# A change to a kernel

A Trainium2 kernel in raw Bass. Each change is traced through the code before it is run; then its result is given, and at the end why.

## The inputs

From the reference program:

~~~python
kernel_name = 'mk_vit_tower_d1_tok_img512_r4_ce720e'
~~~

The reference program's inputs, by name, type and shape:

~~~text
x: float32 [32, 3, 64, 64]
L0_tok_W: float32 [128, 768]
L0_tok_b: float32 [128]
L0_attn_L_param: float32 [128, 64]
L0_attn_P_left: float32 [128, 64, 2]
L0_attn_P_right: float32 [128, 2, 64]
L0_attn_B: float32 [128, 64]
L0_attn_C: float32 [128, 64]
L0_attn_D: float32 [128]
L0_attn_log_dt: float32 [128, 1]
L0_ffn_input_patterns: float32 [512, 128]
L0_ffn_process_input_weights: float32 [256, 512]
L0_ffn_process_values: float32 [256, 64]
L0_ffn_output_input_weights: float32 [512, 64]
L0_ffn_output_patterns: float32 [512, 128]
~~~

## The kernel

This version passes the check below. Parts that the changes do not touch are left out, as marked.

~~~python
import concourse.bass as bass
from concourse import mybir
from contextlib import ExitStack
FP32 = mybir.dt.float32
ALU = mybir.AluOpType
ACT = mybir.ActivationFunctionType
AX = mybir.AxisListType
P = 128
BATCH = 32
PATCHES = 16
TOK = BATCH * PATCHES
TILES = TOK // P
IMGS = P // PATCHES
KC = 6
XG = 3
STATE = 64
TAPS = PATCHES
HALF = TAPS // 2
N_IN, N_PROC, N_OUT, D_PV = 512, 256, 512, 64
K_IN, K_PROC, K_OUT = 64, 128, 64
EPS = 1e-5
GAUSS_MEAN = 0.3989
DENSITY_OUT = 0.2059
AIM_OUT, AIM_PROC = 53, 114
START_OUT = (2.95, 3.1)
STEP_OUT, STEP_PROC = 0.9, 0.85
TINY = 1e-30
PARTS = 8
RANKS = (24, 32, 24)
COUNTS = (3, 2, 3)
LOW = -3.0e38
PICKED = -1.0e38
C_L, C_PL, C_PR, C_B, C_C = 0, STATE, 3 * STATE, 5 * STATE, 6 * STATE
C_D, C_DT = 7 * STATE, 7 * STATE + 1
C_TB = C_DT + 1
SSM_COLS = 7 * STATE + 3
NORM1_AT = (1, 3)
DVE_DIAG = 12
WARM_LAYER = (22, 8, 12, 8, 8, 10, 12)
FIRST_TAPS = 4
WARM = 10
class Layer:
    def __init__(self, sem, run):
        self.picked_in = sem(f"{run}_picked_in")
        self.picked_in_t = sem(f"{run}_picked_in_t")
        self.in_t = sem(f"{run}_in_t")
        self.z_proc = sem(f"{run}_z_proc")
        self.a_proc = sem(f"{run}_a_proc")
        self.top_proc = sem(f"{run}_top_proc")
        self.neg_max = sem(f"{run}_neg_max")
        self.exp_proc = sem(f"{run}_exp_proc")
        self.weights = sem(f"{run}_weights")
        self.inv_sum = sem(f"{run}_inv_sum")
        self.weights_t = sem(f"{run}_weights_t")
        self.w_t = sem(f"{run}_w_t")
        self.agg = sem(f"{run}_agg")
        self.agg_sb = sem(f"{run}_agg_sb")
        self.z_out = sem(f"{run}_z_out")
        self.a_out = sem(f"{run}_a_out")
        self.picked_out = sem(f"{run}_picked_out")
        self.picked_out_t = sem(f"{run}_picked_out_t")
        self.out_t = sem(f"{run}_out_t")
        self.y = sem(f"{run}_y")
        self.result = sem(f"{run}_result")
        self.stored = sem(f"{run}_stored")
def build(nc, x_t, w_t, ssm, ip_t, piw_t, pv, oiw_t, op, out):
    ctx = ExitStack()
    with ctx:
        def sb(name, shape, dtype=FP32):
            return ctx.enter_context(nc.sbuf_tensor(name, shape, dtype))
        def pb(name, shape):
            return ctx.enter_context(nc.psum_tensor(name, shape, FP32))
        def sem(name):
            return ctx.enter_context(nc.semaphore(name))
        xt = sb("xt", [P, 2 * XG, KC // XG, 2 * P])
        wt = sb("wt", [P, KC, P])
        par = sb("par", [P, SSM_COLS])
        ipt = sb("ipt", [P, N_IN])
        piwt = sb("piwt", [P, N_IN // P, N_PROC])
        pvs = sb("pvs", [P, N_PROC // P, D_PV])
        oiwt = sb("oiwt", [D_PV, N_OUT])
# ... lines 82 to 109 left out
        half_bdot = sb("half_bdot", [P, 2])
        wdot = sb("wdot", [P, 2])
        udot = sb("udot", [P, 2])
        decayed_x = sb("decayed_x", [P, STATE])
        decayed_y = sb("decayed_y", [P, STATE])
        half_x = sb("half_x", [P, STATE])
        half_y = sb("half_y", [P, STATE])
        states = sb("states", [P, HALF, STATE])
        adjoint = sb("adjoint", [P, 2, STATE])
        cs = sb("cs", [P, HALF, STATE])
        csum = sb("csum", [P, STATE])
        taps = sb("taps", [P, TAPS])
        tap0 = sb("tap0", [P, 1])
        tap_diag = sb("tap_diag", [P, TAPS, P])
        h_t = sb("h_t", [P, TOK])
        hsq, var1, rstd1 = (sb(name, [P, TILES]) for name in ("hsq", "var1", "rstd1"))
        stats = sb("stats", [P, TILES, 6])
        mv = sb("mv", [P, TILES, 2])
        norm_junk = sb("norm_junk", [P, TILES, P])
        gelu_junk = sb("gelu_junk", [P, 1])
        vare = sb("vare", [P, TILES])
        rstd = sb("rstd", [P, TILES])
        xn = sb("xn", [P, TILES, P])
        xn_t = sb("xn_t", [P, TOK])
        h2_t = sb("h2_t", [P, TOK])
        ipc = sb("ipc", [P, N_IN])
        g1 = sb("g1", [P, TILES, N_IN])
        g2 = sb("g2", [P, TILES, N_PROC])
        g3 = sb("g3", [P, TILES, N_OUT])
        e2 = sb("e2", [P, TILES, N_PROC])
        r1 = sb("r1", [P, TILES, N_IN])
        rt = sb("rt", [P, 2, N_IN])
        rt3 = sb("rt3", [P, N_OUT // P, TOK])
        p2 = sb("p2", [P, TILES, N_PROC])
        top8 = sb("top8", [P, TILES, 8])
        neg_max = sb("neg_max", [P, TILES])
        sum_p = sb("sum_p", [P, TILES])
        inv_sum = sb("inv_sum", [P, TILES])
        agg_t = sb("agg_t", [D_PV, TILES, P])
        o_sb = sb("o_sb", [P, TOK])
        gsum = sb("gsum", [P, 3 * TILES])
        guess = sb("guess", [P, 2, 3 * TILES])
        counted = sb("counted", [P, 3 * TILES, 3])
        slope = sb("slope", [P, 3 * TILES])
        base = sb("base", [P, 3 * TILES])
        start = sb("start", [P, 2, 3 * TILES])
        sign_out = sb("sign_out", [P, 2, N_IN])
        above_out = sb("above_out", [P, N_IN])
        below = sb("below", [P, TILES, N_IN])
        cands = [sb(f"cand{s}", [P, TILES, 8 * PARTS]) for s in range(3)]
        cand_left = [sb(f"cand_left{r}", [P, TILES, 8 * PARTS]) for r in range(max(RANKS) // 8 - 1)]
        ranked = sb("ranked", [P, 3 * TILES, 1 + max(RANKS)])
        last8 = sb("last8", [P, 3 * TILES])
        rank = sb("rank", [P, 3 * TILES])
        thr = sb("thr", [P, 3 * TILES])
        after = sb("after", [P, 3 * TILES])
        pick_a = sb("pick_a", [P, TILES, max(RANKS)])
        pick_b = sb("pick_b", [P, TILES, max(RANKS)])
        side2 = sb("side2", [P, TILES, N_PROC])
        equal2 = sb("equal2", [P, TILES, N_PROC])
        order2 = sb("order2", [P, TILES, N_PROC])
        mask2 = sb("mask2", [P, TILES, N_PROC])
        sides2 = sb("sides2", [P, TILES])
# ... lines 173 to 177 left out
        redo = sb("redo", [1, 1], mybir.dt.int32)
        left = sb("left", [P, N_IN])
        v8 = sb("v8", [P, 8])
        ps_h = pb("ps_h", [P, TOK])
        ps_c = pb("ps_c", [P, TOK])
        ps_t = [pb(f"ps_t{i}", [P, 4, P]) for i in range(2)]
        ps_z = [pb(f"ps_z{i}", [P, N_IN]) for i in range(2)]
        ps_q = [pb(f"ps_q{i}", [P, 2 * N_PROC]) for i in range(2)]
        ps_a = [ps_h, ps_z[1]]
# ... lines 187 to 193 left out
        s_exp = sem("s_exp")
        s_dve = sem("s_dve")
        s_pool = sem("s_pool")
        s_state = sem("s_state")
        s_adjoint = sem("s_adjoint")
        s_ig = sem("s_ig")
        s_y = sem("s_y")
        s_decayed_x = sem("s_decayed_x")
        s_decayed_y = sem("s_decayed_y")
        s_cs = sem("s_cs")
        s_tap = sem("s_tap")
        s_late_tap = sem("s_late_tap")
        s_diag = sem("s_diag")
        s_late_diag = sem("s_late_diag")
        s_opened = sem("s_opened")
        s_warm, s_warmed = sem("s_warm"), sem("s_warmed")
        s_h = sem("s_h")
        s_ht = sem("s_ht")
        s_htok = sem("s_htok")
        s_hsq, s_std1 = sem("s_hsq"), sem("s_std1")
        s_ipc_z, s_ipc = sem("s_ipc_z"), sem("s_ipc")
        s_var, s_rstd = sem("s_var"), sem("s_rstd")
        s_xn, s_xnp, s_xnt = sem("s_xn"), sem("s_xnp"), sem("s_xnt")
        s_conv = sem("s_conv")
        s_h2 = sem("s_h2")
        s_h2tok = sem("s_h2tok")
        s_z1, s_g1 = sem("s_z1"), sem("s_g1")
        s_guess = [[sem(f"s_guess{s}{n}") for n in range(3)] for s in range(3)]
        s_started = sem("s_started")
        s_rank = sem("s_rank")
        s_below = sem("s_below")
        s_thr = sem("s_thr")
        s_side = sem("s_side")
        s_dve_count = [sem(f"s_dve_count{n}") for n in range(3)]
        s_count = [[sem(f"s_count{s}{n}") for n in range(3)] for s in range(3)]
        s_bad = sem("s_bad")
        s_nbad = sem("s_nbad")
        s_redo = sem("s_redo")
        fast, general = Layer(sem, "fast"), Layer(sem, "general")
        STEP = (STEP_OUT, STEP_PROC, STEP_OUT)
        WIDTH = (N_IN, N_PROC, N_OUT)
        PAIRS = ((0, 1), (2, 3))
        NORM2 = ((0,), (1,), (2, 3))
        def on_dve(s, t):
            return s == 0 and t == 0
        def guess_at(s, n, t):
            j = s * TILES + t
            return guess[:, n, j:j + 1] if n < COUNTS[s] - 1 else ranked[:, j, 0:1]
        def count_there(eng, s, n, t):
            if on_dve(s, t):
                eng.wait_ge(s_dve_count[n], 1)
            else:
                eng.wait_ge(s_count[s][n], t + (s > 0))
        vr = par[:, C_PR:C_PR + 2 * STATE].rearrange("p (i n) -> p i n", i=2)
        pl = par[:, C_PL:C_PL + 2 * STATE].rearrange("p (i n) -> p i n", i=2)
        block = ctx.enter_context(nc.Block())
        @block.sync
        def _(sp):
            sp.dma_start(par[:, :], ssm).then_inc(s_par, 16)
            for c in range(2 * XG):
                sp.dma_start(xt[:, c, :, :], x_t[c]).then_inc(s_x[c], 16)
            sp.dma_start(ipt[:, :], ip_t).then_inc(s_ip, 16)
            sp.dma_start(piwt[:, :, :], piw_t).then_inc(s_piw, 16)
# ... lines 257 to 259 left out
            def store(run):
                for tiles in ((0, 1), (2,), (3,)):
                    tokens = slice(tiles[0] * P, (tiles[-1] + 1) * P)
                    sp.wait_ge(run.result, tiles[-1] + 1)
                    sp.dma_start(out[:, tokens], o_sb[:, tokens]).then_inc(run.stored, 16)
                sp.wait_ge(run.stored, 48)
# ... lines 266 to 270 left out
        def _(pool):
            G = nc.gpsimd
# ... lines 273 to 277 left out
            G.iota(iota[:, :], pattern=[[1, max(RANKS)]], base=0, channel_multiplier=0,
                   allow_small_or_imprecise_dtypes=True).then_inc(s_const, 1)
            pool.wait_ge(s_zeroed, 1)
            G.affine_select(out=ident[:, :], in_=ident[:, :], compare_op=ALU.not_equal, fill=1.0,
                            base=0, pattern=[[-1, P]], channel_multiplier=1).then_inc(s_const, 1)
            pool.wait_ge(s_const, 5)
            G.tensor_scalar(centre[:, :], ident[:, :], -1.0 / P, None, ALU.add).then_inc(s_const, 1)
            def norm1_std(n):
                rows = slice(2 * n, 2 * n + 2)
                pool.wait_ge(s_hsq, 2 * n + 2)
                G.tensor_scalar(var1[:, rows], hsq[:, rows], 1.0 / P, EPS, ALU.mult, ALU.add).then_inc(s_pool, 1)
                pool.wait_ge(s_pool, n + 1)
                G.tensor_tensor(rstd1[:, rows], var1[:, rows], minus_half[:, 0:2], ALU.pow).then_inc(s_std1, 1)
            pool.wait_ge(s_ig, 2)
            for i in range(2):
                G.tensor_tensor(yv[:, i, :], vr[:, i, :], ig[:, :], ALU.mult).then_inc(s_y, 1)
            G.tensor_tensor(a_diag[:, :], g_minus[:, :], ig[:, :], ALU.mult).then_inc(s_y, 1)
            pool.wait_ge(s_y, 3)
            G.tensor_tensor(decayed_y[:, :], a_diag[:, :], par[:, C_C:C_C + STATE], ALU.mult).then_inc(s_decayed_y, 1)
            for k in range(HALF):
                pool.wait_ge(s_state, k + 1)
                if k < HALF - 1:
                    G.tensor_tensor(decayed_x[:, :], a_diag[:, :], states[:, k, :], ALU.mult).then_inc(s_decayed_x, 1)
                if k:
                    pool.wait_ge(s_adjoint, k)
                    G.tensor_tensor(decayed_y[:, :], a_diag[:, :], adjoint[:, (k - 1) % 2, :],
                                    ALU.mult).then_inc(s_decayed_y, 1)
                G.tensor_tensor(cs[:, k, :], par[:, C_C:C_C + STATE], states[:, k, :], ALU.mult).then_inc(s_cs, 1)
                if k in NORM1_AT:
                    norm1_std(NORM1_AT.index(k))
            def norm2_std(tiles):
                rows = slice(tiles[0], tiles[-1] + 1)
                pool.wait_ge(s_var, tiles[-1] + 1)
                G.tensor_tensor(rstd[:, rows], vare[:, rows], minus_half[:, 0:len(tiles)],
                                ALU.pow).then_inc(s_rstd, len(tiles))
            def prepare(s, t):
                j = s * TILES + t
                width, density, aim = WIDTH[s], (0.3989 if s == 1 else DENSITY_OUT), (AIM_PROC if s == 1 else AIM_OUT)
                rate = STEP[s] / (2.0 * width * GAUSS_MEAN * width * density)
                mixed = any(on_dve(s, other) for other in PAIRS[t // 2])
                if on_dve(s, t):
                    tiles, factor, shift = slice(j, j + 1), 2 * rate, -2 * aim * rate
                elif mixed:
                    tiles, factor, shift = slice(j, j + 1), -rate, (width - 2 * aim) * rate
                else:
                    tiles, factor, shift = slice(j, j + 2), -rate, (width - 2 * aim) * rate
                G.tensor_scalar(slope[:, tiles], gsum[:, tiles], factor, 0.0, ALU.mult, ALU.add).then_inc(s_pool, 1)
                G.tensor_scalar(base[:, tiles], gsum[:, tiles], shift, 0.0, ALU.mult, ALU.add).then_inc(s_pool, 1)
            starts = [0]
            def first_guess(s, a_done, pair):
                for t in pair:
                    pool.wait_ge(a_done, t + 1)
                    if s != 1:
                        j = s * TILES + t
                        G.tensor_scalar(guess[:, 0, j:j + 1], gsum[:, j:j + 1], START_OUT[s // 2] / WIDTH[s], 0.0,
                                        ALU.mult, ALU.add).then_inc(s_guess[s][0], 1)
                    if on_dve(s, pair[0]) or t == pair[1]:
                        prepare(s, t if on_dve(s, pair[0]) else pair[0])
                    if on_dve(s, t):
                        norm2_std(NORM2[2])
                pool.wait_ge(s_pool, 4 + 2 * (2 * s + pair[0] // 2 + 1))
            def begin_at(s, n, tiles):
                rows = slice(s * TILES + tiles[0], s * TILES + tiles[-1] + 1)
                pool.wait_ge(s_guess[s][n], tiles[-1] + 1)
                G.tensor_tensor(start[:, n, rows], base[:, rows], guess[:, n, rows], ALU.add).then_inc(s_started, 1)
                starts[0] += 1
            def correct(s, n, pair):
                apart = on_dve(s, pair[0])
                if s == 1:
                    begin = base
                else:
                    begin = start[:, n, :]
                    if not apart:
                        begin_at(s, n, pair)
                for t in pair:
                    if apart:
                        begin_at(s, n, (t,))
                    if s != 1:
                        pool.wait_ge(s_started, starts[0])
                    j = s * TILES + t
                    count_there(pool, s, n, t)
                    G.tensor_scalar(guess_at(s, n + 1, t), counted[:, j, n:n + 1], slope[:, j:j + 1],
                                    begin[:, j:j + 1], ALU.mult, ALU.add).then_inc(s_guess[s][n + 1], 1)
                    if s == 1:
                        pool.wait_ge(s_guess[s][n + 1], 2 * t + 1)
                        G.tensor_scalar(guess_at(s, n + 1, t), guess_at(s, n + 1, t), TINY, None,
                                        ALU.max).then_inc(s_guess[s][n + 1], 1)
            def rank_of_kth(s, pair):
                k = K_PROC if s == 1 else K_OUT
                for t in pair:
                    count_there(pool, s, COUNTS[s] - 1, t)
                for t in pair:
                    j = s * TILES + t
                    if on_dve(s, t):
                        tiles, factor, shift = slice(j, j + 1), -1.0, float(k)
                    elif on_dve(s, pair[0]):
                        tiles, factor, shift = slice(j, j + 1), 0.5, k - WIDTH[s] / 2.0
                    elif t == pair[0]:
                        tiles, factor, shift = slice(j, j + 2), 0.5, k - WIDTH[s] / 2.0
                    else:
                        continue
                    last = G.tensor_scalar(rank[:, tiles], counted[:, tiles, COUNTS[s] - 1], factor, shift, ALU.mult, ALU.add)
                last.then_inc(s_rank, 1)
            first, second = PAIRS
            norm2_std(NORM2[0])
            norm2_std(NORM2[1])
            for pair in PAIRS:
                first_guess(0, s_g1, pair)
                for n in range(2):
                    correct(0, n, pair)
                rank_of_kth(0, pair)
            t = second[1]
            G.tensor_tensor(below[:, t, :], sign_out[:, t % 2, :], g1[:, t, :], ALU.mult).then_inc(s_below, 1)
            first_guess(1, fast.a_proc, first)
            correct(1, 0, first)
            rank_of_kth(1, first)
            first_guess(1, fast.a_proc, second)
            correct(1, 0, second)
            rank_of_kth(1, second)
            for pair in PAIRS:
                first_guess(2, fast.a_out, pair)
                for n in range(2):
                    correct(2, n, pair)
                rank_of_kth(2, pair)
        @block.scalar
        def _(act):
            A = nc.scalar
            act.dma_start(wt[:, :, :], w_t).then_inc(s_w, 16)
            act.wait_ge(s_par, 16)
            A.activation(el[:, :], par[:, C_L:C_L + STATE], ACT.Exp).then_inc(s_exp, 1)
            A.activation(dt[:, :], par[:, C_DT:C_DT + 1], ACT.Exp).then_inc(s_exp, 1)
            act.wait_ge(s_const, 6)
            A.activation(gelu_junk[:, :], tiny[:, :], ACT.Gelu).then_inc(s_gelu_table, 1)
            def diagonal(k, value):
                A.activation(tap_diag[:, k, :], ident[:, :], ACT.Copy, scale=value).then_inc(s_diag, 1)
            def tap(k):
                act.wait_ge(s_cs, k + 1)
                A.activation(csum[:, :], cs[:, k, :], ACT.Identity, accum_out=taps[:, k:k + 1]).then_inc(s_tap, 1)
                value = taps[:, k:k + 1]
                if k == 0:
                    act.wait_ge(s_tap, 1)
                    A.activation(tap0[:, :], taps[:, 0:1], ACT.Identity,
                                 bias=par[:, C_D:C_D + 1]).then_inc(s_tap, 1)
                    value = tap0[:, :]
                act.wait_ge(s_tap, k + 2)
                diagonal(k, value)
            def embedded(n):
                act.wait_ge(s_h, n + 1)
                A.activation(h_t[:, n * 2 * P:(n + 1) * 2 * P], ps_a[n][:, 0:2 * P], ACT.Identity,
                             bias=par[:, C_TB:C_TB + 1]).then_inc(s_ht, 1)
            def squares(n):
                act.wait_ge(s_htok, n + 1)
                for t in PAIRS[n]:
                    A.activation(norm_junk[:, t, :], ps_t[n][:, t % 2, :], ACT.Square,
                                 accum_out=hsq[:, t:t + 1]).then_inc(s_hsq, 1)
            def normed(n):
                act.wait_ge(s_std1, n + 1)
                for t in PAIRS[n]:
                    A.activation(xn[:, t, :], ps_t[n][:, t % 2, :], ACT.Copy,
                                 scale=rstd1[:, t:t + 1]).then_inc(s_xn, 1)
            def normed_t(n):
                act.wait_ge(s_xnp, n + 1)
                A.activation(xn_t[:, n * 2 * P:(n + 1) * 2 * P], ps_q[n][:, 0:2 * P], ACT.Copy).then_inc(s_xnt, 1)
# ... lines 441 to 458 left out
            A.activation(ipc[:, :], ps_z[0][:, :], ACT.Copy).then_inc(s_ipc, 1)
            def count(s, n, t, src):
                j = s * TILES + t
                if s == 1 and n == 0:
                    at = tiny[:, 0:1]
                else:
                    act.wait_ge(s_guess[s][n], 2 * (t + 1) if s == 1 else t + 1)
                    at = guess_at(s, n, t)
                if n == 0 and t >= 2 and not on_dve(s, t - 2):
                    count_there(act, s, COUNTS[s] - 1, t - 2)
                elif n == 0 and t < 2 and s:
                    count_there(act, s - 1, COUNTS[s - 1] - 1, t + 2)
                    if s == 1:
                        act.wait_ge(s_below, 1)
                A.activation(sign_out[:, t % 2, 0:WIDTH[s]], src[:, t, :], ACT.Sign, scale=-1.0, bias=at,
                             accum_out=counted[:, j, n:n + 1]).then_inc(s_count[s][n], 1)
            def move_in(run, t):
                act.wait_ge(run.picked_in_t, t + 1)
                A.activation(rt[:, t % 2, :], ps_t[t % 2][:, :, :], ACT.Copy).then_inc(run.in_t, 1)
            def gelu_proc(run, t):
                act.wait_ge(run.z_proc, t + 1)
                j = TILES + t
                A.activation(g2[:, t, :], ps_q[t % 2][:, 0:N_PROC], ACT.Gelu,
                             accum_out=gsum[:, j:j + 1]).then_inc(run.a_proc, 1)
            def exp_proc(run, pair):
                act.wait_ge(run.top_proc, pair[1] + 1)
                rows = slice(pair[0], pair[1] + 1)
                A.mul(neg_max[:, rows], top8[:, rows, 0], -1.0).then_inc(run.neg_max, 1)
                act.wait_ge(run.neg_max, pair[0] // 2 + 1)
                for t in pair:
                    A.activation(e2[:, t, :], g2[:, t, :], ACT.Exp, bias=neg_max[:, t:t + 1]).then_inc(run.exp_proc, 1)
            def move_weights(run, t):
                act.wait_ge(run.weights_t, t + 1)
                A.activation(rt[:, t % 2, 0:N_PROC], ps_t[t % 2][:, 0:2, :], ACT.Copy).then_inc(run.w_t, 1)
            def move_agg(run, t):
                act.wait_ge(run.agg, t + 1)
                A.activation(agg_t[:, t, :], ps_q[t % 2][0:D_PV, 0:P], ACT.Copy).then_inc(run.agg_sb, 1)
            def gelu_out(run, t):
                act.wait_ge(run.z_out, t + 1)
                act.wait_ge(run.inv_sum, t + 1)
                j = 2 * TILES + t
                A.activation(g3[:, t, :], ps_z[t % 2][:, :], ACT.Gelu, scale=inv_sum[:, t:t + 1],
                             accum_out=gsum[:, j:j + 1]).then_inc(run.a_out, 1)
            def move_out(run, t):
                act.wait_ge(run.picked_out_t, t + 1)
                A.activation(rt3[:, :, t * P:(t + 1) * P], ps_t[t % 2][:, :, :], ACT.Copy).then_inc(run.out_t, 1)
            def gelu_in(t):
                act.wait_ge(s_z1, t + 1)
                act.wait_ge(s_rstd, t + 1)
                A.activation(g1[:, t, :], ps_z[t % 2][:, :], ACT.Gelu, scale=rstd[:, t:t + 1],
                             accum_out=gsum[:, t:t + 1]).then_inc(s_g1, 1)
            gelu_in(0)
            gelu_in(1)
            act.wait_ge(s_g1, 2)
            count(0, 0, 1, g1)
            gelu_in(2)
            count(0, 1, 1, g1)
            gelu_in(3)
            count(0, 2, 1, g1)
            act.wait_ge(s_g1, TILES)
            for n in range(3):
                for t in PAIRS[1]:
                    count(0, n, t, g1)
            first, second = PAIRS
            def counts(s, n, pair, src, src_ready):
                for t in pair:
                    if n == 0:
                        act.wait_ge(src_ready, t + 1)
                    count(s, n, t, src)
            def aggregate(run, pair):
                for t in pair:
                    move_weights(run, t)
                for t in pair:
                    move_agg(run, t)
                for t in pair:
                    gelu_out(run, t)
            for t in first:
                move_in(fast, t)
            def side(t):
                act.wait_ge(s_thr, t + 1)
                A.activation(side2[:, t, :], g2[:, t, :], ACT.Sign, scale=-1.0, bias=thr[:, TILES + t:TILES + t + 1],
                             accum_out=sides2[:, t:t + 1]).then_inc(s_side, 1)
            for t in first:
                gelu_proc(fast, t)
            counts(1, 0, first, g2, fast.a_proc)
            for t in second:
                move_in(fast, t)
            counts(1, 1, first, g2, fast.a_proc)
            for t in second:
                gelu_proc(fast, t)
            counts(1, 0, second, g2, fast.a_proc)
            for t in first:
                side(t)
            for pair in PAIRS:
                exp_proc(fast, pair)
            act.wait_ge(s_gelu_table, 1)
            A.activation(gelu_junk[:, :], tiny[:, :], ACT.Gelu).then_inc(s_gelu_table, 1)
            for t in first:
                move_weights(fast, t)
            counts(1, 1, second, g2, fast.a_proc)
            for t in first:
                move_agg(fast, t)
            for t in second:
                side(t)
            for t in first:
                gelu_out(fast, t)
            for n in range(2):
                counts(2, n, first, g3, fast.a_out)
            for t in second:
                move_weights(fast, t)
            counts(2, 2, first, g3, fast.a_out)
            for t in second:
                move_agg(fast, t)
            for t in second:
                gelu_out(fast, t)
            counts(2, 0, second, g3, fast.a_out)
            counts(2, 1, second, g3, fast.a_out)
            for t in first:
                move_out(fast, t)
            counts(2, 2, second, g3, fast.a_out)
            for t in second:
                move_out(fast, t)
            act.wait_ge(s_redo, 1)
            with act.If(act.value_load(redo[0:1, 0:1]) != 0):
                for pair in PAIRS:
                    for t in pair:
                        move_in(general, t)
                    for t in pair:
                        gelu_proc(general, t)
                for pair in PAIRS:
                    exp_proc(general, pair)
# ... lines 590 to 594 left out
        def _(dve):
            V = nc.vector
            steps = [0]
            def step(ins):
                ins.then_inc(s_dve, 1)
                steps[0] += 1
                return steps[0]
            def after_step(n):
                dve.wait_ge(s_dve, n)
            def dot(out_, u, v, j):
                return V.scalar_tensor_tensor(out=junk[:, j, :], in0=u, scalar=1.0, in1=v, op0=ALU.mult,
                                              op1=ALU.mult, accum_out=out_)
            dve.wait_ge(s_par, 16)
            dve.wait_ge(s_exp, 2)
            n = step(V.tensor_scalar(hdt[:, :], dt[:, :], 0.5, None, ALU.mult))
            after_step(n)
            n = step(V.tensor_scalar(g[:, :], el[:, :], hdt[:, 0:1], None, ALU.mult))
            after_step(n)
            n = step(V.tensor_scalar(g_plus[:, :], g[:, :], 1.0, None, ALU.add))
            V.tensor_scalar(g_minus[:, :], g[:, :], -1.0, 1.0, ALU.mult, ALU.add).then_inc(s_ig, 1)
            after_step(n)
# ... lines 616 to 633 left out
            n = step(V.scalar_tensor_tensor(out=det[:, 1:2], in0=one_minus[:, 0:1], scalar=one_minus[:, 3:4],
                                            in1=det[:, 0:1], op0=ALU.mult, op1=ALU.subtract))
            step(V.tensor_scalar(half_bdot[:, :], bdot[:, :], 0.5, None, ALU.mult))
            after_step(n)
            n = step(V.reciprocal(det[:, 2:3], det[:, 1:2]))
# ... lines 639 to 641 left out
            after_step(n)
            step(V.tensor_scalar(xs[:, 0, :], xu[:, 0, :], own[:, 3:4], None, ALU.mult))
            n = step(V.tensor_scalar(xs[:, 1, :], xu[:, 1, :], own[:, 0:1], None, ALU.mult))
            after_step(n - 1)
            step(V.scalar_tensor_tensor(out=xf[:, 0, :], in0=xu[:, 1, :], scalar=other[:, 2:3], in1=xs[:, 0, :],
# ... lines 647 to 653 left out
            def dots(out_, m, v, j):
                for i in range(2):
                    n = step(dot(out_[:, i:i + 1], m[:, i, :], v, j + i))
                return n
# ... lines 658 to 691 left out
            for k in range(DVE_DIAG, TAPS):
                dve.wait_ge(s_late_tap, k - HALF + 1)
                V.tensor_scalar(tap_diag[:, k, :], ident[:, :], taps[:, k:k + 1], None, ALU.mult).then_inc(s_late_diag, 1)
            dve.wait_ge(s_conv, 1)
            for tiles in NORM2:
                tokens = slice(tiles[0] * P, (tiles[-1] + 1) * P)
                V.tensor_tensor(h2_t[:, tokens], ps_c[:, tokens], h_t[:, tokens], ALU.add).then_inc(s_h2, len(tiles))
            for tiles in NORM2:
                dve.wait_ge(s_h2tok, tiles[-1] + 1)
                for t in tiles:
# ... lines 702 to 706 left out
                rows = slice(tiles[0], tiles[-1] + 1)
                V.tensor_scalar(vare[:, rows], mv[:, rows, 1], EPS, None, ALU.add).then_inc(s_var, len(tiles))
            def count_above(s, n, t, src):
                j = s * TILES + t
                dve.wait_ge(s_guess[s][n], t + 1)
                V.tensor_scalar(above_out[:, :], src[:, t, :], guess_at(s, n, t), None, ALU.is_gt, ALU.add,
                                accum_out=counted[:, j, n:n + 1]).then_inc(s_dve_count[n], 1)
            def candidates(s, pair, src, parts):
                width = WIDTH[s]
                size = width // parts
                done = {}
                cand = cands[s]
                for t in pair:
                    if s == 0 and t == TILES - 1:
                        dve.wait_ge(s_below, 1)
                        done[t] = 0
                    else:
                        dve.wait_ge(s_guess[s][COUNTS[s] - 1], 2 * (t + 1) if s == 1 else t + 1)
                        done[t] = step(V.scalar_tensor_tensor(out=below[:, t, 0:width], in0=src[:, t, :],
                                                              scalar=guess_at(s, COUNTS[s] - 1, t), in1=src[:, t, :],
                                                              op0=ALU.is_le, op1=ALU.mult))
                for t in pair:
                    if done[t]:
                        after_step(done[t])
                    for q in range(parts):
                        done[t] = step(V.max(out=cand[:, t, 8 * q:8 * q + 8],
                                             in_=below[:, t, q * size:(q + 1) * size]))
                held = {t: cand for t in pair}
                for r in range(RANKS[s] // 8):
                    for t in pair:
                        j = s * TILES + t
                        after_step(done[t])
                        done[t] = step(V.max(out=ranked[:, j, 1 + 8 * r:9 + 8 * r], in_=held[t][:, t, 0:8 * parts]))
                    if r < RANKS[s] // 8 - 1:
                        for t in pair:
                            j = s * TILES + t
                            after_step(done[t])
                            source, held[t] = held[t], cand_left[r]
                            done[t] = step(V.match_replace(out=held[t][:, t, 0:8 * parts],
                                                           in_to_replace=ranked[:, j, 1 + 8 * r:9 + 8 * r],
                                                           in_values=source[:, t, 0:8 * parts], imm_value=LOW))
            def threshold(s, pair):
                dve.wait_ge(s_rank, 2 * s + pair[0] // 2 + 1)
                after_step(steps[0])
                for t in pair:
                    j = s * TILES + t
                    pick = V.scalar_tensor_tensor(out=pick_a[:, t, 0:RANKS[s]], in0=iota[:, 0:RANKS[s]],
                                                  scalar=rank[:, j:j + 1], in1=ranked[:, j, 0:RANKS[s]],
                                                  op0=ALU.is_equal, op1=ALU.mult, accum_out=thr[:, j:j + 1])
                    if s == 1:
                        pick.then_inc(s_thr, 1)
                    else:
                        m = step(pick)
                if s != 1:
                    for t in pair:
                        j = s * TILES + t
                        step(V.scalar_tensor_tensor(out=pick_b[:, t, 0:RANKS[s]], in0=iota[:, 0:RANKS[s]],
                                                    scalar=rank[:, j:j + 1], in1=ranked[:, j, 1:RANKS[s] + 1],
                                                    op0=ALU.is_equal, op1=ALU.mult, accum_out=after[:, j:j + 1]))
                    after_step(m)
            def prove_patterns(s):
                rows = slice(s * TILES, (s + 1) * TILES)
                at = 3 * (s // 2)
                after_step(steps[0])
                n = step(V.tensor_reduce(out=last8[:, rows], in_=cands[s][:, :, 7:8 * PARTS:8],
                                         axis=AX.X, op=ALU.max))
                step(V.tensor_tensor(proofs[:, at, :], ranked[:, rows, 1], ranked[:, rows, 0], ALU.is_lt))
                step(V.tensor_tensor(proofs[:, at + 1, :], after[:, rows], thr[:, rows], ALU.is_lt))
                after_step(n)
                step(V.tensor_tensor(proofs[:, at + 2, :], last8[:, rows], thr[:, rows], ALU.is_lt))
            def prove_process():
                step(V.tensor_scalar(proofs[:, 6, :], n_tied2[:, :], 0.0, None, ALU.is_ge))
                step(V.tensor_tensor(proofs[:, 7, :], order2[:, :, N_PROC - 1], n_tied2[:, :], ALU.is_ge))
            def keep_largest(s, pair, src, done):
                candidates(s, pair, src, PARTS)
                threshold(s, pair)
                for t in pair:
                    j = s * TILES + t
                    V.scalar_tensor_tensor(out=r1[:, t, :], in0=src[:, t, :], scalar=thr[:, j:j + 1],
                                           in1=src[:, t, :], op0=ALU.is_ge, op1=ALU.mult).then_inc(done, 1)
            def finish_weights(run, tiles, mask, scalar, op0):
                for t in tiles:
                    dve.wait_ge(run.exp_proc, t + 1)
                    V.scalar_tensor_tensor(out=p2[:, t, :], in0=mask(t), scalar=scalar, in1=e2[:, t, :],
                                           op0=op0, op1=ALU.mult, accum_out=sum_p[:, t:t + 1]).then_inc(run.weights, 1)
                dve.wait_ge(run.weights, t + 1)
                rows = slice(tiles[0], t + 1)
                V.reciprocal(inv_sum[:, rows], sum_p[:, rows]).then_inc(run.inv_sum, len(tiles))
            for n in range(3):
                count_above(0, n, 0, g1)
            for pair in PAIRS:
                keep_largest(0, pair, g1, fast.picked_in)
            def row_maxima(pair):
                for t in pair:
                    dve.wait_ge(fast.a_proc, t + 1)
                    V.max(out=top8[:, t, :], in_=g2[:, t, :]).then_inc(fast.top_proc, 1)
            row_maxima(PAIRS[0])
            for pair in PAIRS:
                candidates(1, pair, g2, PARTS)
                threshold(1, pair)
                if pair == PAIRS[0]:
                    row_maxima(PAIRS[1])
                else:
                    prove_patterns(0)
                for t in pair:
                    dve.wait_ge(s_side, t + 1)
                    n = step(V.tensor_scalar(equal2[:, t, :], side2[:, t, :], 0.0, None, ALU.is_equal))
                rows = slice(pair[0], pair[1] + 1)
                step(V.tensor_scalar(half_sides2[:, rows], sides2[:, rows], 0.5, K_PROC - N_PROC / 2.0,
# ... lines 816 to 833 left out
            def results(run, pair):
                for t in pair:
                    tokens = slice(t * P, (t + 1) * P)
                    dve.wait_ge(run.y, t + 1)
                    V.tensor_tensor(o_sb[:, tokens], ps_y[t % 2][:, 0:P], h2_t[:, tokens], ALU.add).then_inc(run.result, 1)
# ... lines 839 to 848 left out
            with dve.If(dve.value_load(redo[0:1, 0:1]) != 0):
                def mark_largest(src, width, k):
                    for r in range(k // 8):
                        now = src if r == 0 else left[:, 0:width]
                        n = step(V.max(out=v8[:, :], in_=now))
                        after_step(n)
                        n = step(V.match_replace(out=left[:, 0:width], in_to_replace=v8[:, :], in_values=now,
                                                 imm_value=LOW))
                        after_step(n)
                def keep_marked(src, t, done):
                    V.scalar_tensor_tensor(out=r1[:, t, :], in0=left[:, :], scalar=PICKED, in1=src[:, t, :],
                                           op0=ALU.is_le, op1=ALU.mult).then_inc(done, 1)
                    dve.wait_ge(done, t + 1)
                for t in range(TILES):
                    mark_largest(g1[:, t, :], N_IN, K_IN)
                    keep_marked(g1, t, general.picked_in)
                for t in range(TILES):
                    dve.wait_ge(general.a_proc, t + 1)
                    V.max(out=top8[:, t, :], in_=g2[:, t, :]).then_inc(general.top_proc, 1)
                for t in range(TILES):
                    mark_largest(g2[:, t, :], N_PROC, K_PROC)
                    finish_weights(general, (t,), lambda t: left[:, 0:N_PROC], PICKED, ALU.is_le)
                for t in range(TILES):
# ... lines 872 to 877 left out
        def _(pe):
            T = nc.tensor
            def keep_warm(products):
                for _ in range(products):
                    last = T.matmul(ps_h[:, 0:P], warm[:, 0:P], warm[:, 0:P], start=True, stop=True)
                last.then_inc(s_warmed, 1)
            pe.wait_ge(s_warm, 1)
            keep_warm(WARM)
            pe.wait_ge(s_warmed, 1)
            pe.wait_ge(s_w, 16)
            def embed(n, groups):
                for c in groups:
                    pe.wait_ge(s_x[n * XG + c], 16)
                    for i in range(KC // XG):
                        k = c * (KC // XG) + i
                        last = T.matmul(ps_a[n][:, 0:2 * P], wt[:, k, :], xt[:, n * XG + c, i, :],
                                        start=(k == 0), stop=(k == KC - 1))
                if k == KC - 1:
                    last.then_inc(s_h, 1)
            def tokens_in_front(n):
                pe.wait_ge(s_ht, n + 1)
                for t in PAIRS[n]:
                    last = T.matmul(ps_t[n][:, t % 2, :], h_t[:, t * P:(t + 1) * P], centre[:, :], start=True,
                                    stop=True)
                last.then_inc(s_htok, 1)
# ... lines 903 to 908 left out
            def channels_in_front(n):
                pe.wait_ge(s_xn, 2 * n + 2)
                for t in PAIRS[n]:
                    last = T.transpose(ps_q[n][:, (t % 2) * P:(t % 2 + 1) * P], xn[:, t, :], ident[:, :])
                last.then_inc(s_xnp, 1)
            def convolve(first, images, taps_now):
                tokens = slice(first * PATCHES, (first + images) * PATCHES)
                src = xn_t[:, tokens].rearrange("p (b n) -> p b n", b=images)
                dst = ps_c[:, tokens].rearrange("p (b n) -> p b n", b=images)
                for k in taps_now:
                    if k < DVE_DIAG:
                        pe.wait_ge(s_diag, k + 1)
                    else:
                        pe.wait_ge(s_late_diag, k - DVE_DIAG + 1)
                    last = T.matmul(dst[:, :, k:], tap_diag[:, k, :], src[:, :, 0:PATCHES - k],
                                    start=False, stop=(k == TAPS - 1))
                return last
# ... lines 926 to 929 left out
            convolve(0, BATCH // 2, range(2))
            pe.wait_ge(s_ip, 16)
            T.matmul(ps_z[0][:, :], centre[:, :], ipt[:, :], start=True, stop=True).then_inc(s_ipc_z, 1)
            channels_in_front(1)
            convolve(0, BATCH // 2, range(2, FIRST_TAPS))
            pe.wait_ge(s_xnt, 2)
            convolve(BATCH // 2, BATCH // 2, range(FIRST_TAPS))
            convolve(0, BATCH, range(FIRST_TAPS, TAPS)).then_inc(s_conv, 1)
            def norm2_tokens(tiles):
                for t in tiles:
                    pe.wait_ge(s_h2, t + 1)
                    T.transpose(ps_norm2[t][:, 0:P], h2_t[:, t * P:(t + 1) * P], ident[:, :]).then_inc(s_h2tok, 1)
            def match_input(t):
                if t >= 2:
                    pe.wait_ge(s_g1, t - 1)
                T.matmul(ps_z[t % 2][:, :], h2_t[:, t * P:(t + 1) * P], ipc[:, :], start=True,
                         stop=True).then_inc(s_z1, 1)
            norm2_tokens((0, 1))
            pe.wait_ge(s_ipc, 1)
            match_input(0)
            norm2_tokens((2, 3))
            for t in range(1, TILES):
                match_input(t)
            def transposes(src, t, chunks, done):
                for c in range(chunks):
                    last = T.transpose(ps_t[t % 2][:, c, :], src[:, t, c * P:(c + 1) * P], ident[:, :])
                last.then_inc(done, 1)
            def layer(run):
                pe.wait_ge(s_piw, 16)
                warmed = run is fast
                if warmed:
                    count_there(pe, 0, 2, 0)
                    keep_warm(WARM_LAYER[0])
                for n, pair in enumerate(PAIRS):
                    if warmed and n:
                        keep_warm(WARM_LAYER[1])
                    for t in pair:
                        pe.wait_ge(run.picked_in, t + 1)
                        if t >= 2:
                            pe.wait_ge(run.in_t, t - 1)
                        transposes(r1, t, N_IN // P, run.picked_in_t)
                    for t in pair:
                        pe.wait_ge(run.in_t, t + 1)
                        if t >= 2:
                            pe.wait_ge(run.a_proc, t - 1)
                        for c in range(N_IN // P):
                            last = T.matmul(ps_q[t % 2][:, 0:N_PROC], rt[:, t % 2, c * P:(c + 1) * P],
                                            piwt[:, c, :], start=(c == 0), stop=(c == N_IN // P - 1))
                        last.then_inc(run.z_proc, 1)
                pe.wait_ge(s_pv, 16)
                pe.wait_ge(s_oiw, 16)
                if warmed:
                    keep_warm(WARM_LAYER[2])
                    pe.wait_ge(fast.top_proc, TILES)
                for n, pair in enumerate(PAIRS):
                    if warmed:
                        keep_warm(WARM_LAYER[3 + n])
                    for t in pair:
                        pe.wait_ge(run.weights, t + 1)
                        if t >= 2:
                            pe.wait_ge(run.w_t, t - 1)
                        transposes(p2, t, N_PROC // P, run.weights_t)
                    if warmed:
                        keep_warm(5)
                    pe.wait_ge(run.a_proc, TILES)
                    for t in pair:
                        pe.wait_ge(run.w_t, t + 1)
# ... lines 997 to 1003 left out
                    if warmed:
                        keep_warm(1)
                    for t in pair:
                        pe.wait_ge(run.agg_sb, t + 1)
# ... lines 1008 to 1012 left out
                for n, pair in enumerate(PAIRS):
                    if warmed:
                        keep_warm(WARM_LAYER[5 + n])
                    for t in pair:
                        pe.wait_ge(run.picked_out, t + 1)
                        if t >= 2:
                            pe.wait_ge(run.out_t, t - 1)
                        transposes(r1, t, N_OUT // P, run.picked_out_t)
                    for t in pair:
                        pe.wait_ge(run.out_t, t + 1)
# ... lines 1023 to 1034 left out
def kernel(**inputs):
# ... lines 1036 to 1040 left out
    arrays = {
# ... lines 1042 to 1046 left out
        "ip_t": a["L0_ffn_input_patterns"].T,
        "piw_t": a["L0_ffn_process_input_weights"].T.reshape(N_IN // P, P, N_PROC).transpose(1, 0, 2),
        "pv": a["L0_ffn_process_values"].reshape(N_PROC // P, P, D_PV).transpose(1, 0, 2),
        "oiw_t": a["L0_ffn_output_input_weights"].T,
# ... lines 1051 to 1054 left out
    aps = [nc.dram_tensor(k, v.shape, mybir.dt.from_np(v.dtype), kind="ExternalInput").ap()
           for k, v in arrays.items()]
    out = nc.dram_tensor("out", (P, TOK), FP32, kind="ExternalOutput").ap()
# ... lines 1058 to 1061 left out
~~~

## The check

Each version is built for the chip and then run in the instruction-level simulator with its race detector on. The run must end, and the outputs must be finite and agree with the reference within bounds. A version can fail by a data race, a semaphore race, a deadlock, NaN or inf, wrong values, a read of memory that it has not written, or a refusal by the build. The simulator fills memory that was never written with NaN and refuses most reads of bytes that still belong to an earlier tile.

## Change 1, to the kernel above

~~~diff
--- before.py
+++ after.py
@@ -138,6 +138,7 @@
         g3 = sb("g3", [P, TILES, N_OUT])
         e2 = sb("e2", [P, TILES, N_PROC])
         r1 = sb("r1", [P, TILES, N_IN])
+        kept = sb("kept", [P, N_IN])
         rt = sb("rt", [P, 2, N_IN])
         rt3 = sb("rt3", [P, N_OUT // P, TOK])
         p2 = sb("p2", [P, TILES, N_PROC])
@@ -222,6 +223,8 @@
         s_started = sem("s_started")
         s_rank = sem("s_rank")
         s_below = sem("s_below")
+        s_kept = sem("s_kept")
+        s_thr_in = sem("s_thr_in")
         s_thr = sem("s_thr")
         s_side = sem("s_side")
         s_dve_count = [sem(f"s_dve_count{n}") for n in range(3)]
@@ -331,10 +334,10 @@
                         j = s * TILES + t
                         G.tensor_scalar(guess[:, 0, j:j + 1], gsum[:, j:j + 1], START_OUT[s // 2] / WIDTH[s], 0.0,
                                         ALU.mult, ALU.add).then_inc(s_guess[s][0], 1)
+                    if s == 0 and t == 1:
+                        norm2_std(NORM2[2])
                     if on_dve(s, pair[0]) or t == pair[1]:
                         prepare(s, t if on_dve(s, pair[0]) else pair[0])
-                    if on_dve(s, t):
-                        norm2_std(NORM2[2])
                 pool.wait_ge(s_pool, 4 + 2 * (2 * s + pair[0] // 2 + 1))
             def begin_at(s, n, tiles):
                 rows = slice(s * TILES + tiles[0], s * TILES + tiles[-1] + 1)
@@ -391,6 +394,12 @@
             first_guess(1, fast.a_proc, first)
             correct(1, 0, first)
             rank_of_kth(1, first)
+            t = second[1]
+            pool.wait_ge(s_thr_in, 1)
+            G.tensor_scalar(kept[:, :], g1[:, t, :], thr[:, t:t + 1], None, ALU.is_ge).then_inc(s_kept, 1)
+            pool.wait_ge(s_kept, 1)
+            pool.wait_ge(fast.picked_in, t)
+            G.tensor_tensor(r1[:, t, :], kept[:, :], g1[:, t, :], ALU.mult).then_inc(fast.picked_in, 1)
             first_guess(1, fast.a_proc, second)
             correct(1, 0, second)
             rank_of_kth(1, second)
@@ -544,11 +553,14 @@
             for t in second:
                 move_in(fast, t)
             counts(1, 1, first, g2, fast.a_proc)
-            for t in second:
-                gelu_proc(fast, t)
-            counts(1, 0, second, g2, fast.a_proc)
+            gelu_proc(fast, second[0])
+            act.wait_ge(fast.a_proc, second[0] + 1)
+            count(1, 0, second[0], g2)
             for t in first:
                 side(t)
+            gelu_proc(fast, second[1])
+            act.wait_ge(fast.a_proc, TILES)
+            count(1, 0, second[1], g2)
             for pair in PAIRS:
                 exp_proc(fast, pair)
             act.wait_ge(s_gelu_table, 1)
@@ -755,6 +767,8 @@
                                                   op0=ALU.is_equal, op1=ALU.mult, accum_out=thr[:, j:j + 1])
                     if s == 1:
                         pick.then_inc(s_thr, 1)
+                    elif j == TILES - 1:
+                        pick.then_inc(s_thr_in, 1)
                     else:
                         m = step(pick)
                 if s != 1:
@@ -781,6 +795,8 @@
                 candidates(s, pair, src, PARTS)
                 threshold(s, pair)
                 for t in pair:
+                    if s == 0 and t == TILES - 1:
+                        continue
                     j = s * TILES + t
                     V.scalar_tensor_tensor(out=r1[:, t, :], in0=src[:, t, :], scalar=thr[:, j:j + 1],
                                            in1=src[:, t, :], op0=ALU.is_ge, op1=ALU.mult).then_inc(done, 1)
~~~

### Trace

1. The diff, hunk by hunk.
 - Hunk 1 adds an SBUF tensor `kept`, [128, 512] FP32, 2048 bytes per partition.
 - Hunk 2 adds semaphores `s_kept` and `s_thr_in`.
 - Hunk 3 (`first_guess`, Pool): `norm2_std(NORM2[2])` moves from after `prepare` at s=0, t=0 to before `prepare` at s=0, t=1. It touches `rstd[:, 2:4]` and `s_rstd`.
 - Hunk 4 (Pool body): after `rank_of_kth(1, first)` come a wait on `s_thr_in`, a write of `kept`, two waits, and a write of `r1[:, 3, :]` that increments `fast.picked_in`.
 - Hunk 5 (Activation): `gelu_proc` and `count(1, 0, ..)` for tiles 2 and 3 are interleaved with `side(0)` and `side(1)`.
 - Hunk 6 (`threshold`, Vector): the pick with j == 3 increments `s_thr_in` instead of `s_dve`.
 - Hunk 7 (`keep_largest`, Vector): s=0, t=3 is skipped, so Vector no longer writes `r1[:, 3, :]` there.

2. Hunks 1 and 2. The growth is 2 KiB, and parts of the allocation list are left out, so no total can be formed. `kept` is written in full by the `G.tensor_scalar` and then read by the `G.tensor_tensor` behind `pool.wait_ge(s_kept, 1)`. No unwritten byte is read.

3. Hunk 3. Does the move starve a waiter of `s_rstd`?
 - Pool now waits for `s_g1` >= 2, writes guess 1, and only then runs `norm2_std((2, 3))`, which needs `s_var` >= 4.
 - Activation runs `gelu_in(0)`, `gelu_in(1)`, then `count(0, 0, 1, g1)`, which needs `s_guess[0][0]` >= 2. That increment precedes the moved call. `gelu_in(2)` then needs `s_rstd` >= 3.
 - `gelu_in(1)` needs only `s_rstd` >= 2, given by `NORM2[0]` and `NORM2[1]` before the pair loop.
 - `s_var` reaches 4 from Vector's norm loop, which stands before `count_above`. PE's `norm2_tokens((2, 3))` precedes `match_input(1)`, so nothing there waits on tile 1's GELU.
 - `s_pool`: two increments from `norm1_std`, then two from `prepare(0, 0)` and two from `prepare(0, 1)`, give 6, which equals 4 + 2 * 1. The move adds none. This hunk closes.

4. Hunk 6. The pick for t=3 no longer counts in `steps`.
 - In `threshold(0, (2, 3))`, t=2 sets `m`, so `after_step(m)` covers the pick of tile 2. `keep_largest` now reads only `thr[:, 2:3]` there.
 - `prove_patterns(0)` reads `thr[:, 0:4]` behind `after_step(steps[0])`. Does that still cover tile 3's pick? Later steps, the two `pick_b` and all of `candidates(1, ..)`, were issued after it and are counted. The skill states VectorE's queue is strict FIFO but also that a same-engine read after write needs a semaphore; here the wait is on much later instructions of that engine. That is a weak suspicion at most.
 - For s=2, j runs 8 to 11, so the branch is not taken.

5. Hunk 7 with hunk 4: the count of `fast.picked_in`. Vector gives 1, 2, 3 for tiles 0, 1, 2. Pool waits `pool.wait_ge(fast.picked_in, t)` with t=3, then gives the fourth. No wait for 4 can be met by another increment, and the two incrementing engines are ordered. There is no semaphore race.

6. Hunk 4, the operands. `g1[:, 3, :]` was written by `gelu_in(3)`, and Pool saw `s_g1` >= 4 in `first_guess(0, s_g1, (2, 3))`. `thr[:, 3:4]` is ordered by `s_thr_in`. All are SBUF, so the skill's rule that GpSimd cannot touch PSUM is kept. The product `kept * g1` equals the old is_ge-then-mult value.

7. Hunk 4, its place in Pool's stream. What must have happened before Pool reaches `pool.wait_ge(s_thr_in, 1)`?
 - `first_guess(1, fast.a_proc, first)` needs `a_proc` >= 2.
 - `correct(1, 0, first)` needs `s_count[1][0]` >= 1, then 2.
 - `rank_of_kth(1, first)` runs `count_there(pool, s, COUNTS[s] - 1, t)` with s=1, COUNTS[1] - 1 = 1. `on_dve(1, t)` is false, so the wait is `s_count[1][1]` >= 1, then >= 2.
 - Thus the fourth `picked_in` increment stands behind two increments of `s_count[1][1]`.

8. Who increments `s_count[1][1]`? Only Activation's `count(1, 1, ..)`, issued by `counts(1, 1, first, g2, fast.a_proc)`. The printed order in that engine's stream is:
 - `move_in(fast, 0)` and `move_in(fast, 1)`;
 - `gelu_proc` 0 and 1;
 - `counts(1, 0, first, ..)`;
 - `for t in second: move_in(fast, t)`;
 - only then `counts(1, 1, first, ..)`.
 `move_in(fast, 2)` needs `picked_in_t` >= 3, and `move_in(fast, 3)` needs `act.wait_ge(run.picked_in_t, t + 1)`, that is 4.

9. Who brings `picked_in_t` to 4? PE's `layer(fast)`, second pair, t=3: `pe.wait_ge(run.picked_in, t + 1)` for 4, then `transposes(r1, 3, ..)` increments it once. These lines are printed. Before the change Vector's `keep_largest(0, second, ..)` gave that fourth increment, with no dependence on layer 1. Now only Pool gives it.

10. Closing the loop with values.
 - Activation stands at `picked_in_t` >= 4, value 3.
 - PE stands at `picked_in` >= 4, value 3.
 - Pool stands in `rank_of_kth(1, first)` at `s_count[1][1]` >= 1, value 0.
 - Activation alone could raise that, after the wait at which it stands.
 Could another increment break it? `general.picked_in` is a different semaphore, and `s_count[1][1]` has no other source. Vector's `candidates(1, first)` proceeds on `s_guess[1][1]`, but `threshold(1, first)` then waits for `s_rank` >= 3, which is Pool's stalled instruction. Nothing frees the cycle.

11. Hunk 5, briefly. `side(0)` needs `s_thr` >= 1, which depends on Pool's rank for the first pair. `gelu_proc(fast, 3)` after `side(1)` would still feed `first_guess(1, .., second)`, which Pool runs after that rank, so this reordering adds no cycle of its own. It is never reached.

12. Weighing. The three-engine cycle Pool → Activation → PE → Pool does not depend on timing and is met on every schedule, before `prove_patterns(0)` could show anything from step 4. Lines left out of `layer` and the kernel do not matter, because all four deciding waits are printed. The forecast is a deadlock.

Verdict before the run: it deadlocks (chance of passing: 3 in 100).

### Result

The version deadlocked.

~~~text
DeadlockException: Deadlock detected!
simulate(): machine quiescent with 12 timeline(s) still parked — deadlock:
  Core 0: PE waits for PL, PL waits for ACT, ACT waits for PE.
  The program has branches, so an instruction said to be still to come may never run.
  Core 0: PE is stuck at I-1943 (EventSemaphore, just before kernel.py:971): fast_picked_in (Sem181) is 3 and must be >= 4. PL I-235 (TensorTensor, kernel.py:402) would add 1, but comes 4 instructions after I-229, where PL is stuck.
  Core 0: PL is stuck at I-229 (EventSemaphore, just before kernel.py:382): s_count11 (Sem173) is 0 and must be >= 1. ACT I-430 (Activation, kernel.py:482) would add 1, but comes 1 instruction after I-428, where ACT is stuck; 3 more instructions would add to it.
  Core 0: ACT is stuck at I-428 (Activation, kernel.py:486): fast_picked_in_t (Sem182) is 3 and must be >= 4. PE I-1947 (Matmult, kernel.py:971) would add 1, but comes 4 instructions after I-1943, where PE is stuck.
  Core 0: DVE is stuck at I-973 (EventSemaphore, just before kernel.py:765): s_rank (Sem160) is 2 and must be >= 3. PL I-230 (TensorScalarPtr, kernel.py:382) would add 1, but comes 1 instruction after I-229, where PL is stuck; 3 more instructions would add to it.
  Core 0: SP is stuck at I-65 (DMACopy, kernel.py:267): fast_result (Sem201) is 0 and must be >= 
~~~

## Trying a fix

Step 10 found this cycle: PE is stuck at fast_picked_in 3 of 4, PL at s_count11 0 of 1, ACT at fast_picked_in_t 3 of 4. The repair must issue Pool's fourth increment ahead of the wait in rank_of_kth(1, first).

~~~diff
--- before.py
+++ after.py
@@ -394,5 +394,4 @@
             first_guess(1, fast.a_proc, first)
             correct(1, 0, first)
-            rank_of_kth(1, first)
             t = second[1]
             pool.wait_ge(s_thr_in, 1)
@@ -401,4 +400,5 @@
             pool.wait_ge(fast.picked_in, t)
             G.tensor_tensor(r1[:, t, :], kept[:, :], g1[:, t, :], ALU.mult).then_inc(fast.picked_in, 1)
+            rank_of_kth(1, first)
             first_guess(1, fast.a_proc, second)
             correct(1, 0, second)
~~~

Before the block Pool now needs only s_count[1][0] at 2, which Activation gives before move_in(fast, 2). Vector's s_thr_in needs s_rank at 2, already given. The fourth picked_in then frees PE, Activation and rank_of_kth(1, first). Tile 3's pick stays ordered before prove_patterns(0) through Pool's later s_guess[1][1]. Counts and space are unchanged; the left-out lines and the never-reached reordering of side carry the remaining risk. Chance of passing: 92 in 100.

The patched version passed the check.

The run confirms that the order change lets the program end with agreeing outputs; the patched version was not run on a chip. The patch cures the ring and keeps every hunk, though none was tested alone. `rank_of_kth(1, first)` now stands behind the block. Placing `move_in` for tiles 2 and 3 after `counts(1, 1, first, ..)` would also break the ring, so the "must" in the try is too strong. The forecast's "needs only" is false: `first_guess` also needs `a_proc` at 2.

## Why change 1 failed

The rule comes from the code and the message: a wait cannot be met when an increment that it still needs can come only from behind a wait that depends on it.

`rank_of_kth(1, first)` and `move_in(fast, 3)` stand in the passing kernel too. There Vector's `keep_largest(0, ..)` gave all four `fast.picked_in` increments without needing layer 1.

A chip should hang too (not run): the Trainium skill's page on debugging hangs names unsatisfiable semaphore waits as a usual cause.

The trace in hindsight. Steps 7 to 10 decided it, and the ring they close is the one in the message.

Step 8 is false in one detail: `s_count[1][1]` is raised by "Only Activation's `count(1, 1, ..)`, issued by `counts(1, 1, first, g2, fast.a_proc)`". `counts(1, 1, second, ..)` raises it as well. That makes four increments in all, which agrees with I-430 plus "3 more instructions". All of them lie behind I-428, so the ring stands.

Step 12 speaks of "all four deciding waits"; the ring itself has three, and DVE's wait on `s_rank` only follows from it.

The doubt in step 4 falls away. The patched version keeps tile 3's pick out of `steps` and passes. The code shows an order as well: Pool waits for `s_thr_in` before it raises `s_guess[1][1]` for tiles 2 and 3, and Vector waits for that in `candidates(1, second)`, ahead of `prove_patterns(0)`.

To carry over. When a change moves an increment of a semaphore to another engine's queue, or later in its own, list every wait that now stands in front of it there and follow each to its producer, checking whether that producer waits, directly or through other engines, on the moved increment.
